# A change to a kernel

A Trainium2 kernel in Tile for eight cores. Each change is traced through the code before it is run; then its result is given, and at the end why.

## The inputs

From the reference program:

~~~python
kernel_name = 'mk_adj_resnorm_d4_adj_r2_f2558d'
~~~

The reference program's inputs, by name, type and shape, before any split over the cores:

~~~text
x: bfloat16 [4096, 128]
adj: bfloat16 [4096, 4096]
L0_gnn_W: bfloat16 [128, 128]
L0_gnn_a: bfloat16 [256, 1]
L1_gnn_gcn_w: bfloat16 [128, 128]
L1_gnn_gcn_b: bfloat16 [128]
L1_gnn_ln_g: bfloat16 [128]
L1_gnn_ln_b: bfloat16 [128]
L1_gnn_w_in: bfloat16 [128, 512]
L1_gnn_conv_w: bfloat16 [256, 4]
L1_gnn_conv_b: bfloat16 [256]
L1_gnn_w_xp: bfloat16 [256, 40]
L1_gnn_w_dt: bfloat16 [8, 256]
L1_gnn_b_dt: bfloat16 [256]
L1_gnn_A_log: bfloat16 [256, 16]
L1_gnn_D_skip: bfloat16 [256]
L1_gnn_w_out: bfloat16 [256, 128]
L2_gnn_W: bfloat16 [128, 128]
L2_gnn_b: bfloat16 [128]
L3_gnn_h0: bfloat16 [4096, 128]
L3_gnn_a: bfloat16 [256, 1]
L3_gnn_temp: bfloat16 [5]
~~~

## The kernel

This version passes the check below. Parts that the changes do not touch are left out, as marked.

~~~python
import concourse.bass as bass
from concourse import mybir
from concourse.masks import make_identity
A = mybir.AluOpType
F = mybir.ActivationFunctionType
AX = mybir.AxisListType
BF = mybir.dt.bfloat16
F32 = mybir.dt.float32
I32 = mybir.dt.int32
GROUPS = [list(range(8))]
SAFE = 18.0
def input_shard_spec():
    return {"L3_gnn_h0": (("core_a", "core_b", "hbm"), None)}
def kernel(tc, ins, outs):
    nc = tc.nc
    out = outs[0]
    x_in, adj = ins["x"], ins["adj"]
    sb = tc.sbuf_pool(name="sb", bufs=1)
    psp = tc.psum_pool(name="psp", bufs=1)
    with sb as sp, psp as pp:
        K = Kern(tc, nc, sp, pp, ins, out)
        K.run()
class Kern:
    def __init__(self, tc, nc, sp, pp, ins, out):
        self.tc, self.nc, self.sp, self.pp, self.ins, self.out = tc, nc, sp, pp, ins, out
    def sb(self, shape, dt=BF, name=None, tag=None, bufs=None):
        kw = {}
        if tag is not None:
            kw["tag"] = tag
        if bufs is not None:
            kw["bufs"] = bufs
        return self.sp.tile(shape, dt, name=name or tag, **kw)
    def ps(self, bank, shape, dt=F32, name=None, bufs=None):
        kw = {} if bufs is None else {"bufs": bufs}
        return self.pp.tile(shape, dt, name=name or bank, tag=bank, **kw)
    def gather(self, dst, src):
        tc = self.tc
        with tc.collective(replica_groups=GROUPS, shared_outs=[dst], sems=1) as cc:
            (s,) = cc.sems
            inc = cc.remote_dma_broadcast_einops(dst, src, remote_sem=s, repeat="R p f -> S p R f")
            cc.wait_inc(s, inc, acquire=[dst])
    def gathers(self, pairs):
        tc = self.tc
        with tc.collective(replica_groups=GROUPS, shared_outs=[d for d, _, _ in pairs], sems=len(pairs)) as cc:
            sems = list(cc.sems)
            incs = [cc.remote_dma_broadcast_einops(v, src, remote_sem=s, **pat) for s, (d, src, (v, pat)) in zip(sems, pairs)]
            for s, inc, (d, _, _) in zip(sems, incs, pairs):
                cc.wait_inc(s, inc, acquire=[d])
    def ag(self, dst, src):
        return (dst, src, (dst, dict(repeat="R p f -> S p R f")))
    def warm(self, bank, n):
        t = self.ps(bank, [128, 512], F32, name="warm")
        for k in range(n):
            self.nc.tensor.matmul(t[:], self.idb[:], self.mask[:, k, :], start=True, stop=True)
    def ln_stats(self, v, h, o=None):
        nc = self.nc
        st = self.sb([128, 2, 6], F32, tag="ln_st", name="ln_st", bufs=2)
        mv = self.sb([128, 2, 2], F32, tag="ln_mv", name="ln_mv", bufs=2)
        o = 2 * h if o is None else o
        for m in range(2):
            nc.vector.bn_stats(st[:, m, :], v[:, o + m, :])
        for m in range(2):
            nc.vector.bn_aggr(mv[:, m, :], st[:, m, :])
        return mv
    def ln_rstd(self, mv):
        nc = self.nc
        rs = self.sb([128, 2], F32, tag="ln_rs", name="ln_rs", bufs=2)
        nc.scalar.activation(rs[:], mv[:, :, 1], F.Ln, bias=self.eps[:])
        nc.scalar.activation(rs[:], rs[:], F.Exp, scale=-0.5)
        return rs
    def ln_shift(self, mv, rs):
        nm = self.sb([128, 2], F32, tag="ln_nm", name="ln_nm", bufs=2)
        self.nc.vector.scalar_tensor_tensor(nm[:], mv[:, :, 0], -1.0, rs[:], A.mult, A.mult)
        return nm
    def prep_rows(self, S1_ps):
        nc = self.nc
        R = self.sb([128, 512], BF, tag="R", name="R")
        nc.scalar.activation(R[:], S1_ps[:], F.Exp, scale=0.8)
        S1 = self.sb([128, 512], F32, tag="hs1", name="S1", bufs=2)
        nc.vector.tensor_copy(S1[:], S1_ps[:])
        self.am = self.sb([128, 3], F32, tag="am", name="am")
        nc.vector.tensor_reduce(self.am[:, 2:3], S1[:], AX.X, A.max, apply_absolute_value=True)
        self.R, self.S1 = R, S1
        self.colv = self.sb([128, 5, 32], F32, tag="colv", name="colv")
    def prep_cols(self, lo, hi, slot):
        nc, cv = self.nc, self.colv
        s2 = cv[:, 0, lo:hi]
        nc.scalar.activation(cv[:, 1, lo:hi], s2, F.Exp)
        nc.scalar.activation(cv[:, 2, lo:hi], s2, F.Exp, scale=0.2)
        nc.vector.tensor_scalar(cv[:, 3, lo:hi], s2, 0.8, None, A.mult)
        nc.vector.tensor_scalar(cv[:, 4, lo:hi], s2, 0.2, None, A.mult)
        nc.vector.tensor_reduce(self.am[:, slot:slot + 1], s2, AX.X, A.max, apply_absolute_value=True)
    def range_flag(self):
        return self.range_test(self.range_max())
    def range_max(self):
        nc = self.nc
        am1 = self.sb([128, 1], F32, tag="am1", name="am1")
        nc.vector.tensor_reduce(am1[:], self.am[:], AX.X, A.max)
        amT = self.ps("b7", [1, 128], F32, name="amT")
        nc.tensor.transpose(amT[:], am1[:], self.idf[:])
        return amT
    def range_test(self, amT):
        nc = self.nc
        amx = self.sb([1, 1], F32, tag="amx", name="amx")
        nc.vector.tensor_reduce(amx[:], amT[:], AX.X, A.max)
        flag = self.sb([1, 1], I32, tag="flag", name="flag")
        nc.vector.tensor_scalar(flag[:], amx[:], SAFE, None, A.is_gt)
        return flag
    def score_act(self, pt, k):
        cv = self.colv
        tmp = self.sb([128, 512], F32, tag="dA2", name="ptmp", bufs=3)
        self.nc.scalar.activation(tmp[:], self.S1[:], F.Relu, bias=cv[:, 3, k:k + 1], scale=0.8)
        self.nc.scalar.activation(pt[:, k, :], tmp[:], F.Exp, bias=cv[:, 4, k:k + 1])
    def score_dve(self, pt, k):
        cv = self.colv
        self.nc.vector.tensor_scalar(pt[:, k, :], self.R[:], cv[:, 1, k:k + 1], cv[:, 2, k:k + 1], A.mult, A.max)
    def score_mask(self, eng, pt, mview, q, lo, hi):
        if hi > lo:
            for a, b, mv in mview(q, lo, hi):
                eng.tensor_tensor(pt[:, 4 * q + a:4 * q + b, :], pt[:, 4 * q + a:4 * q + b, :], mv, A.mult)
    def safe_scores(self, pt, mview, big):
        nc = self.nc
        V = nc.vector
        s2b = lambda q: self.colv[:, 0, 4 * q:4 * q + 4].unsqueeze(2).to_broadcast([128, 4, 512])
        run = self.sb([128, 512], F32, tag="dB", name="fb_run", bufs=3)
# ... lines 126 to 131 left out
            m1 = self.sb([128, 512], F32, tag="dB", name="fb_m", bufs=3)
            V.tensor_reduce(m1[:], t[:].rearrange("p a f -> p f a"), AX.X, A.max)
            V.tensor_tensor(run[:], run[:], m1[:], A.max)
        mx = self.sb([128, 512], F32, tag="dB", name="fb_mx", bufs=3)
# ... lines 136 to 147 left out
    def safe_sums(self, out, pt, rhs, K, gram=None):
        nc = self.nc
        V, T = nc.vector, nc.tensor
# ... lines 151 to 155 left out
        ts = self.sb([128, 512], F32, tag="dB", name="fb_ts", bufs=3)
        V.tensor_copy(ts[:], tT[:])
        ds = self.sb([128, 512], F32, tag="dB", name="fb_ds", bufs=3)
# ... lines 159 to 164 left out
            qs = self.sb([128, 512], F32, tag="dB", name="fb_qs", bufs=3)
# ... lines 166 to 174 left out
    def run(self):
        tc, nc, ins = self.tc, self.nc, self.ins
        sb, ps = self.sb, self.ps
        x_in, adj = ins["x"], ins["adj"]
        nc.scalar.preload_act_table_set("natural_log_exp_and_others")
        V, S, G, T = nc.vector, nc.scalar, nc.gpsimd, nc.tensor
        ET = mybir.EngineType
        with tc.manual_schedule(engines={ET.PE, ET.Activation, ET.DVE, ET.Pool, ET.SP}):
# ... lines 183 to 208 left out
            idb = sb([128, 128], BF, name="idb")
            self.idb = idb
            ones = sb([128, 128], BF, name="ones")
            orow = sb([1, 256], BF, name="orow")
            onesm = sb([128, 128], BF, name="onesm")
            cen = sb([128, 128], BF, name="cen")
            eps = sb([128, 1], F32, name="eps")
            self.eps = eps
            one_c = sb([128, 1], F32, name="one_c")
# ... lines 218 to 220 left out
            w = {}
            def load(name, shape, ap, dt=BF, tag=None):
                t = sb(shape, dt, name="w_" + name, tag=tag)
                with nc.allow_non_contiguous_dma(reason="small"):
                    nc.sync.dma_start(t[:], ap)
                w[name] = t
                return t
# ... lines 228 to 235 left out
            load("gcn_b", [128, 1], col("L1_gnn_gcn_b"))
            load("ln_g", [128, 1], col("L1_gnn_ln_g"))
            load("ln_b", [128, 1], col("L1_gnn_ln_b"))
            load("conv_b", [1, 256], row("L1_gnn_conv_b"))
            load("b_dt", [1, 256], row("L1_gnn_b_dt"))
            load("D", [128, 2], col2("L1_gnn_D_skip"))
            alog = sb([128, 2, 2], BF, name="alog")
# ... lines 243 to 256 left out
            WT = sb([128, 128], name="WT")
# ... lines 258 to 264 left out
            s2_ps = ps("b7", [128, 32], F32, name="s2_ps")
# ... lines 266 to 297 left out
            def l0_sums(ks, ns):
                for k in ks:
                    for n in ns:
                        T.matmul(hp_ps[n // 2][:, n % 2, :], pt[:, k, n * 128:(n + 1) * 128], Wh[:, k, 0:129], start=(k == 0 and n % 2 == 0), stop=(k == 31), skip_group_check=True)
# ... lines 302 to 313 left out
            V.tensor_scalar(xm[:], xl[:], 1.0, None, A.subtract)
            selr = sb([128, 2, 128], name="selr")
            V.tensor_copy(selr[:].rearrange("a h (d n) -> a h d n", n=16), idf[:, 0:16].rearrange("a (h d) -> a h d", h=2).unsqueeze(3).to_broadcast([128, 2, 8, 16]))
            wk = sb([128, 4, 256], name="wk", tag="wk")
            for k in range(4):
                G.tensor_tensor(wk[:, k, :], w["w_in"][:, 0:256], w["conv_w"][:, 0, :, k], A.mult)
            rden = sb([128, 4], F32, tag="rden", name="rden")
            eh = sb([128, 4, 128], F32, tag="f_b", name="eh")
            hr0 = sb([128, 4, 128], F32, tag="f_a", name="hr0")
# ... lines 323 to 333 left out
            def elu(h):
                V.scalar_tensor_tensor(v0[:, sl2[h], :], hr0[:, sl2[h], :], 0.0, xm[:, sl2[h], :], A.max, A.add)
                V.scalar_tensor_tensor(v0[:, sl2[h], :], eh[:, sl2[h], :], 1.0, v0[:, sl2[h], :], A.min, A.add)
            mvs, lns = [None, None], [None, None]
            def ln_apply(v, out, h, rs):
                for m in range(2):
                    V.tensor_scalar(out[:, m, :], v[:, 2 * h + m, :], mvs[h][:, m, 0:1], rs[:, m:m + 1], A.subtract, A.mult)
# ... lines 341 to 355 left out
            Asc = sb([128, 2, 2], F32, name="Asc")
            S.activation(Asc[:], alog[:], F.Exp)
            V.tensor_scalar(Asc[:], Asc[:], -1.0, None, A.mult)
            lng = sb([128, 1], F32, name="lng")
            V.tensor_copy(lng[:], w["ln_g"][:])
            lnb = sb([128, 1], F32, name="lnb")
            V.tensor_copy(lnb[:], w["ln_b"][:])
            gcb = sb([128, 1], F32, name="gcb")
            V.tensor_copy(gcb[:], w["gcn_b"][:])
            Dsk = sb([128, 2], F32, name="Dsk")
            V.tensor_copy(Dsk[:], w["D"][:])
            wBC = sb([128, 2, 2, 8, 16], name="wBC")
            for c in range(2):
                for j in range(2):
                    V.tensor_copy(wBC[:, c, j], w["w_xp"][:, c, 8 + 16 * j:24 + 16 * j].unsqueeze(1).to_broadcast([128, 8, 16]))
            self.warm("b6", 18)
            hm = sb([128, 1], F32, name="hm")
            self.first_core_flag(hm, ones)
            co = sb([128, 5], F32, name="co")
            S.activation(co[:], w["temp"][:], F.Exp, scale=-1.0)
            V.tensor_scalar(co[:], co[:], 1.0, None, A.add)
            V.reciprocal(co[:], co[:])
# ... lines 378 to 394 left out
            def l1_agg(ch, lo, hi):
                for e in range(lo, hi):
                    gh, r_, m = order[e]
                    lw = xg1[:, gh, r_, m * 128:(m + 1) * 128]
                    k = 4 * r_ + 2 * gh + m
                    if ch == 0:
                        T.matmul(ag_ps[0][:], lw, adjX[:, k, 0:272], start=(e == 0), stop=(e == 31))
                    else:
                        T.matmul(ag_ps[1][:], lw, adjT[:, k, 256:512], start=(e == 0), stop=(e == 31))
            hn = sb([128, 520], BF, tag="hn", name="hn")
# ... lines 405 to 407 left out
            NN = (259, 256)
            a1 = two(lambda h: sb([128, 259], BF, tag="h_c", name="a1", bufs=2))
            hr = two(lambda h: sb([128, 259], BF, tag="h_a", name="hr", bufs=2))
            rsd = two(lambda h: sb([128, 259], F32, tag="rsd", name="rsd", bufs=2))
            sg = [sb([128, 2, 256], F32, tag=t, name="sg") for t in ("f_a", "f_c")]
            sp_ = [sb([128, 2, 256], F32, tag=t, name="sp_") for t in ("f_b", "sz")]
            dtu = two(lambda h: sb([128, 2, 2, 256], BF, name="dtu", tag="hC", bufs=2))
            BCs = two(lambda h: sb([128, 2, 256], BF, name="BCs", tag="BCs", bufs=2))
            P = {}
            def st_a1(h):
                S.copy(a1[h][:, 0:NN[h]], ag_ps[0][:, 13:272] if h == 0 else ag_ps[1][:])
            def st_gcn(h):
                P["h", h] = ps("b%d" % (2 + h), [128, 259], F32, name="h_ps")
                T.matmul(P["h", h][:, 0:NN[h]], w["gcn_w"][:], a1[h][:, 0:NN[h]], start=True, stop=True)
            def st_relu(h):
                V.tensor_scalar(hr[h][:, 0:NN[h]], P["h", h][:, 0:NN[h]], gcb[:], 0.0, A.add, A.max)
            def st_cen(h):
                P["c", h] = ps("b%d" % (4 + h), [128, 259], F32, name="hc_ps")
                T.matmul(P["c", h][:, 0:NN[h]], cen[:], hr[h][:, 0:NN[h]], start=True, stop=True)
            def st_sq(h):
                P["q", h] = sb([128, 259], BF, tag="h_c", name="hq", bufs=2)
                S.activation(P["q", h][:, 0:NN[h]], P["c", h][:, 0:NN[h]], F.Square)
            def st_var(h):
                P["v", h] = ps("b%d" % (2 + h), [128, 259], F32, name="var_ps")
                T.matmul(P["v", h][:, 0:NN[h]], onesm[:], P["q", h][:, 0:NN[h]], start=True, stop=True)
            def st_rstd(h):
                S.activation(rsd[h][:, 0:NN[h]], P["v", h][:, 0:NN[h]], F.Ln, bias=eps[:])
                S.activation(rsd[h][:, 0:NN[h]], rsd[h][:, 0:NN[h]], F.Exp, scale=-0.5)
            def st_hn(h):
                hv = hn[:, 259 * h:259 * h + NN[h]]
                V.tensor_tensor(hv, P["c", h][:, 0:NN[h]], rsd[h][:, 0:NN[h]], A.mult)
                V.tensor_scalar(hv, hv, lng[:], lnb[:], A.mult, A.add)
                if h == 0:
                    V.tensor_scalar(hn[:, 0:3], hn[:, 0:3], hm[:], None, A.mult)
            def st_xc(h):
                xc_ps = P["x", h] = ps("b%d" % (6 + h), [128, 2, 256], F32, name="xc_ps")
                for c in range(2):
                    T.matmul(xc_ps[:, c, :], w["conv_b"][:, c * 128:(c + 1) * 128], orow[:, 0:256], start=True, stop=False, skip_group_check=True)
                    for k in range(4):
                        T.matmul(xc_ps[:, c, :], wk[:, k, c * 128:(c + 1) * 128], hn[:, 256 * h + k:256 * h + k + 256], start=False, stop=(k == 3), skip_group_check=True)
            def st_sig(h):
                S.activation(sg[h][:], P["x", h][:], F.Exp, scale=-1.0)
                S.activation(sg[h][:], sg[h][:], F.Ln, bias=one_c[:])
                S.activation(sg[h][:], sg[h][:], F.Exp, scale=-1.0)
            def st_u(h):
                V.tensor_tensor(u[:, h], P["x", h][:], sg[h][:], A.mult)
            def st_dt(h):
                dt_ps = P["d", h] = ps("b%d" % (4 + h), [128, 2, 256], F32, name="dt_ps")
                for co_ in range(2):
                    T.matmul(dt_ps[:, co_, :], w["b_dt"][:, co_ * 128:(co_ + 1) * 128], orow[:, 0:256], start=True, stop=False, skip_group_check=True)
                    for c in range(2):
                        T.matmul(dt_ps[:, co_, :], wdtc[:, c, co_ * 128:(co_ + 1) * 128], u[:, h, c, :], start=False, stop=(c == 1), skip_group_check=True)
            def st_bc(h):
                P["b", h] = ps("b%d" % h, [128, 2, 256], F32, name="BC_ps")
                for j in range(2):
                    for c in range(2):
                        T.matmul(P["b", h][:, j, :], wBC[:, c, j].rearrange("p d n -> p (d n)"), u[:, h, c, :], start=(c == 0), stop=(c == 1))
            def st_bcs(h):
                S.copy(BCs[h][:], P["b", h][:])
            def st_sp(h):
                S.activation(sp_[h][:], P["d", h][:], F.Exp)
                S.activation(sp_[h][:], sp_[h][:], F.Ln, bias=one_c[:])
            def st_dtu(h):
                V.scalar_tensor_tensor(dtu[h][:, :, 0, :], sp_[h][:], 88.0, P["d", h][:], A.min, A.max)
                V.tensor_tensor(dtu[h][:, :, 1, :], dtu[h][:, :, 0, :], u[:, h], A.mult)
            sz = sb([128, 2, 2, 256], BF, name="sz", tag="sz2")
            uds = sb([128, 2, 2, 256], BF, name="uds", tag="uds")
            zz = [sb([128, 2, 256], F32, tag="zz", name="zz") for t in range(2)]
            def st_z(h):
                z_ps = P["z", h] = ps("b%d" % (2 + h), [128, 2, 256], F32, name="z_ps")
                for c in range(2):
                    T.matmul(z_ps[:, c, :], w["w_in"][:, 256 + c * 128:256 + (c + 1) * 128], hn[:, 3 + 256 * h:259 + 256 * h], start=True, stop=True)
            def st_zsig(h):
                S.activation(zz[h][:], P["z", h][:], F.Exp, scale=-1.0)
                S.activation(zz[h][:], zz[h][:], F.Ln, bias=one_c[:])
                S.activation(zz[h][:], zz[h][:], F.Exp, scale=-1.0)
            def st_uds(h):
                V.tensor_tensor(sz[:, h], P["z", h][:], zz[h][:], A.mult)
                for c in range(2):
                    V.tensor_scalar(uds[:, h, c, :], u[:, h, c, :], Dsk[:, c:c + 1], None, A.mult)
                V.tensor_tensor(uds[:, h], uds[:, h], sz[:, h], A.mult)
            dum = lambda n: self.warm("b1", n)
            l1_agg(0, 0, 16)
            wxT_ps = ps("b3", [8, 2, 128], BF, name="wxT_ps")
            for c in range(2):
                T.transpose(wxT_ps[:, c, :], w["w_xp"][:, c, 0:8], idb[:])
            wxT = sb([8, 2, 128], name="wxT")
            V.tensor_copy(wxT[:], wxT_ps[:])
            l1_agg(0, 16, 32)
            wdtc_ps = ps("b4", [128, 2, 256], F32, name="wdtc_ps")
            for c in range(2):
                T.matmul(wdtc_ps[:, c, :], wxT[:, c, :], w["w_dt"][:], start=True, stop=True)
# ... lines 500 to 502 left out
            wdtc = sb([128, 2, 256], name="wdtc")
            S.copy(wdtc[:], wdtc_ps[:])
            ysel = sb([128, 2, 32], name="ysel")
# ... lines 506 to 511 left out
            st_cen(0); st_sq(0)
            l1_agg(1, 16, 23)
            st_var(0); st_rstd(0)
            l1_agg(1, 23, 32)
            st_a1(1); st_hn(0); st_gcn(1); st_relu(1)
            st_xc(0); st_cen(1); st_sq(1); st_sig(0)
            st_var(1); dum(4); st_rstd(1); st_u(0); st_hn(1)
            st_dt(0); st_bc(0); st_sp(0); st_xc(1); st_bcs(0); st_dtu(0)
            st_sig(1); st_z(0); dum(4); st_u(1); st_zsig(0)
            st_dt(1); st_bc(1); st_sp(1); st_bcs(1)
            st_uds(0); st_dtu(1)
            st_z(1); st_zsig(1); st_uds(1)
            a2a = lambda h: (dtr[0:16, h], dtu[h][:].rearrange("p c q t -> p (c q t)"), (dtr[0:16, h].rearrange("a r c q t -> a r (c q t)"), dict(rearrange="R (S a) f -> S a R f")))
            bcg = lambda h, j: self.ag(BCg[j][:, h], BCs[h][:, j, :])
            self.gathers([bcg(0, 0), bcg(0, 1), a2a(0), bcg(1, 0), a2a(1), bcg(1, 1)])
            ysend = sb([64, 8, 512], BF, name="ysend", tag="xg_b")
            units = [(R, c) for R in range(8) for c in range(2)]
            on_pool = (2, 5, 7, 10, 12)
            tl = {}
            g4 = lambda t: t[:].rearrange("p g (h t) -> p g h t", h=2)
            bc = lambda R, j: BCg[j][:, :, R, :].unsqueeze(1).to_broadcast([128, 2, 2, 256])
            def prep(i):
                R, c = units[i]
                ur = sb([128, 2, 512], BF, tag="ur", name="ur", bufs=2)
                dA = sb([128, 2, 512], F32, tag="dA2", name="dA", bufs=3)
                for hh in range(2):
                    ur_ps = ps("b%d" % (2 + 2 * (i % 2) + hh), [128, 512], F32, name="ur_ps")
                    T.matmul(ur_ps[:], selr[:, hh, :], dtr[:, :, R, c, 1, :], start=True, stop=True)
                    S.copy(ur[:, hh, :], ur_ps[:])
                for hh in range(2):
                    dr_ps = ps("b%d" % hh, [128, 512], F32, name="dr_ps")
                    T.matmul(dr_ps[:], selr[:, hh, :], dtr[:, :, R, c, 0, :], start=True, stop=True)
                    S.activation(dA[:, hh, :], dr_ps[:], F.Exp, scale=Asc[:, c, hh:hh + 1])
                dB = sb([128, 2, 512], BF, tag="dB", name="dB", bufs=3)
                (V if i == 0 else G).tensor_tensor(g4(dB), g4(ur), bc(R, 0), A.mult)
                tl[i] = (dA, dB)
            def main(i):
                R, c = units[i]
                dA, dB = tl[i]
                hs = sb([128, 2, 512], BF, tag="hs%d" % c, name="hs", bufs=2)
                for hh in range(2):
                    V.tensor_tensor_scan(hs[:, hh, :], dA[:, hh, :], dB[:, hh, :], 0.0 if R == 0 else tl["h", i - 2][:, hh, 511:512], A.mult, A.add)
                tl["h", i] = hs
            def post(i):
                R, c = units[i]
                if c == 0:
                    tl["y", R] = ps("b6", [64, 512], F32, name="y_ps")
                hC = sb([128, 2, 512], BF, tag="hC", name="hC", bufs=2)
                (G if i in on_pool else V).tensor_tensor(g4(hC), g4(tl["h", i]), bc(R, 1), A.mult)
                tl["c", i] = hC
            def ysum(i):
                R, c = units[i]
                y_ps, hC = tl["y", R], tl["c", i]
                for hh in range(2):
                    T.matmul(y_ps[32 * c:32 * c + 32, :], ysel[:, hh, :], hC[:, hh, :], start=(hh == 0), stop=(hh == 1), skip_group_check=True)
                if c == 1:
                    S.copy(ysend[:, R, :], y_ps[:])
            deg_ps = ps("b7", [128, 4], F32, name="deg")
            prep(0)
            prep(1)
            for i in range(15):
                main(i)
                if i + 2 < 16:
                    prep(i + 2)
                if i < 4:
                    for k in range(32):
                        T.matmul(deg_ps[:, i:i + 1], adjT[:, k, i * 128:(i + 1) * 128], ones[:, 0:1], start=(k == 0), stop=(k == 31))
                post(i)
                if i >= 1:
                    ysum(i - 1)
            dis = sb([128, 4], F32, name="dis")
            S.activation(dis[:], deg_ps[:], F.Ln, bias=one_c[:])
            S.activation(dis[:], dis[:], F.Exp, scale=-0.5)
            dA, dB = tl[15]
            hs = sb([128, 2, 512], BF, tag="hs1", name="hs", bufs=2)
            hC = sb([128, 2, 512], BF, tag="hC", name="hC", bufs=2)
            tl["c", 15] = hC
            for hh in range(2):
                V.tensor_tensor_scan(hs[:, hh, :], dA[:, hh, :], dB[:, hh, :], tl["h", 13][:, hh, 511:512], A.mult, A.add)
                V.tensor_tensor(hC[:, hh, :].rearrange("p (h t) -> p h t", h=2), hs[:, hh, :].rearrange("p (h t) -> p h t", h=2), BCg[1][:, :, 7, :], A.mult)
            ysum(14)
            ysum(15)
            yr = sb([128, 2, 512], BF, name="yr", tag="wk")
            mo_ps = [ps("b%d" % (4 + h), [128, 2, 128], F32, name="mo_ps") for h in range(2)]
            def mo_add(h, src, first, last):
                for m in range(2):
                    for c in range(2):
                        T.matmul(mo_ps[h][:, m, :], src(c)[:, m * 128:(m + 1) * 128], w["w_out"][:, c, :], start=(first and m == 0 and c == 0), stop=(last and c == 1), skip_group_check=True)
            for h in range(2):
                mo_add(h, lambda c: uds[:, h, c, :], True, False)
                for m in range(2):
                    T.matmul(mo_ps[h][:, m, :], idb[:], x1b[h][:, m, :], start=False, stop=False, skip_group_check=True)
                    T.matmul(mo_ps[h][:, m, :], idb[:], x1l[:, 2 * h + m, :], start=False, stop=False, skip_group_check=True)
# ... lines 605 to 637 left out
            def l2_agg(ch, lo, hi):
                for e in range(lo, hi):
                    gh, r_, m = order[e]
                    T.matmul(ag2_ps[ch][:], yg[:, gh, r_, m * 128:(m + 1) * 128], adjT[:, 4 * r_ + 2 * gh + m, ch * 256:(ch + 1) * 256], start=False, stop=(e == 31), skip_group_check=True)
# ... lines 642 to 651 left out
            def l2_out(h):
                for m in range(2):
                    T.matmul(o2_ps[h][:, m, :], a2[h][:, m * 128:(m + 1) * 128], w["W2"][:], start=True, stop=True)
            def l2_ln(h):
                for m in range(2):
                    V.scalar_tensor_tensor(t2[:, 2 * h + m, :], o2_ps[h][:, m, :], dis[:, 2 * h + m:2 * h + m + 1], w["b2"][:], A.mult, A.add)
                V.scalar_tensor_tensor(v2[:, sl2[h], :], t2[:, sl2[h], :], 0.0, x2[:, sl2[h], :], A.max, A.add)
                mvs[h] = self.ln_stats(v2, h)
            def l2_pay(h):
                rs = lns[h] = self.ln_rstd(mvs[h])
                for n in (2 * h, 2 * h + 1):
                    V.scalar_tensor_tensor(xa[:, n, :], v2[:, n, :], 1.0, w["a3b"][:], A.mult, A.mult, accum_out=fr[:, n:n + 1])
                V.scalar_tensor_tensor(fr[:, sl2[h]], mvs[h][:, :, 0], nsa[:], fr[:, sl2[h]], A.mult, A.add)
                V.tensor_tensor(f2[:, sl2[h]], fr[:, sl2[h]], rs[:], A.mult)
                ln_apply(v2, pay[:, h, :, 0:128], h, rs)
                V.tensor_copy(pay[:, h, :, 130], f2[:, sl2[h]])
                V.tensor_tensor(pay[:, h, :, 131], f2[:, sl2[h]], pay[:, h, :, 130], A.subtract)
            R = sb([128, 512], BF, tag="R", name="R")
            S13_ps = ps("b5", [128, 512], F32, name="S13_ps")
            def l3_T(h):
                x3T_ps = ps("b4", [128, 2, 128], BF, name="x3T_ps")
                for m in range(2):
                    T.transpose(x3T_ps[:, m, :], pay[:, h, m, 0:128], idb[:])
                V.tensor_copy(x3T[:, 256 * h:256 * h + 256], x3T_ps[:])
                T.matmul(S13_ps[:, 256 * h:256 * h + 256], a3r[:], x3T[:, 256 * h:256 * h + 256], start=(h == 0), stop=True, skip_group_check=True)
# ... lines 677 to 697 left out
            def mv3(q, lo, hi):
                h, rp = q // 4, q % 4
                res = []
                for a in (0, 2):
                    l, u_ = max(lo, a), min(hi, a + 2)
                    if u_ > l:
                        kb = 4 * (2 * rp + a // 2) + 2 * h
                        res.append((l, u_, mask[:, kb + l - a:kb + u_ - a, :]))
                return res
# ... lines 707 to 709 left out
            def l3_agg(ks, ns):
                for k in ks:
                    for n in ns:
                        T.matmul(ag3[n // 2][:, n % 2, :], pt3[:, k, n * 128:(n + 1) * 128], pgv[:, k // 16, k % 16, 0:129], start=(k == 0 and n % 2 == 0), stop=(k == 31), skip_group_check=True)
            def l3_gram(ks):
                for k in ks:
                    for n in range(4):
                        blk = pt3[:, k, n * 128:(n + 1) * 128]
                        T.matmul(gram[:, n, :], blk, blk, start=(k == 0 and n == 0), stop=(k == 31), skip_group_check=True)
            KS = 26
            def l3_both(lo, hi):
                for k in range(lo, min(hi, KS)):
                    l3_agg((k,), range(4))
                    l3_gram((k,))
# ... lines 724 to 768 left out
            def ft_rd(h):
                V.reciprocal(rd3[:, sl2[h]].unsqueeze(2), ag3[h][:, :, 128:129])
            def ft_rs(h, first):
                V.tensor_tensor(rsn[:, sl2[h]], (sq if first else rsn)[:, sl2[h]], rd3[:, sl2[h]], A.mult)
            def ft_t(h):
                for n in (2 * h, 2 * h + 1):
                    V.scalar_tensor_tensor(fta[:, n, :], ag3[h][:, n % 2, 0:128], rd3[:, n:n + 1], x3c[:, n, :], A.mult, A.add)
            def ft_f(h):
                for n in (2 * h, 2 * h + 1):
                    V.scalar_tensor_tensor(ft[:, n, :], x3[:, n, :], rsn[:, n:n + 1], fta[:, n, :], A.mult, A.add)
            def ft_cl(h):
                V.tensor_scalar(cl[:, sl2[h], :], ft[:, sl2[h], :], -1e-6, 1e-6, A.max, A.min)
            def ft_b(h):
                V.tensor_tensor(ftb[h][:], ft[:, sl2[h], :], cl[:, sl2[h], :], A.subtract)
# ... lines 783 to 804 left out
            def pu(h, ks):
                for k in ks:
                    for m in range(2):
                        T.matmul(pu_ps[h][:, m, :], pt3[:, k, 2 * h + m::4], fg[:, k // 16, (k % 16) // 2, (k % 2) * 128:(k % 2 + 1) * 128], start=(k == 0 and m == 0), stop=(k == 31), skip_group_check=True)
# ... lines 809 to 829 left out
            for h in range(2):
                nc.sync.dma_start(self.out[:, :].rearrange("(r p n) f -> p r n f", n=4, p=128)[:, :, 2 * h:2 * h + 2, :].rearrange("p r n f -> p r (n f)"), og[:, h])
    def first_core_flag(self, hm, ones):
        nc = self.nc
        z = self.sb([128, 8], F32, name="hmrow")
        nc.vector.memset(z[:], 1.0)
        nc.vector.memset(z[:, 0:1], 0.0)
        vp = nc.vector.partition_id()
        nc.vector.tensor_copy(hm[:], z[:, bass.ds(vp, 1)])
~~~

## The check

Each version is built for the chip and then run in the instruction-level simulator with its race detector on. The run must end, and the outputs must be finite and agree with the reference within bounds. A version can fail by a data race, a semaphore race, a deadlock, NaN or inf, wrong values, a read of memory that it has not written, or a refusal by the build. The simulator fills memory that was never written with NaN and refuses most reads of bytes that still belong to an earlier tile. Tile gives a tile its slot at its first write; tiles of one tag take their slots in the order in which the code first writes them, while other ready work may be reordered; a deadlock over slots is found when the kernel is built.

## Change 1, to the kernel above

~~~diff
--- before.py
+++ after.py
@@ -209,7 +209,10 @@
             idb = sb([128, 128], BF, name="idb")
             self.idb = idb
             ones = sb([128, 128], BF, name="ones")
-            orow = sb([1, 256], BF, name="orow")
+            orow = sb([5, 256], BF, name="orow")
+            tri = sb([5, 3], F32, name="tri")
+            V.memset(tri[:], 1.0)
+            G.affine_select(out=tri[:], in_=tri[:], compare_op=A.is_ge, fill=0.0, base=-3, pattern=[[1, 3]], channel_multiplier=1)
             onesm = sb([128, 128], BF, name="onesm")
             cen = sb([128, 128], BF, name="cen")
             eps = sb([128, 1], F32, name="eps")
@@ -236,7 +239,11 @@
             load("gcn_b", [128, 1], col("L1_gnn_gcn_b"))
             load("ln_g", [128, 1], col("L1_gnn_ln_g"))
             load("ln_b", [128, 1], col("L1_gnn_ln_b"))
-            load("conv_b", [1, 256], row("L1_gnn_conv_b"))
+            cb5 = sb([5, 256], BF, name="cb5")
+            cwT = sb([4, 256], BF, name="cwT")
+            with nc.allow_non_contiguous_dma(reason="small"):
+                nc.sync.dma_start(cb5[4:5, :], row("L1_gnn_conv_b"))
+                nc.sync.dma_start(cwT[:], ins["L1_gnn_conv_w"][:, :].rearrange("d k -> k d"))
             load("b_dt", [1, 256], row("L1_gnn_b_dt"))
             load("D", [128, 2], col2("L1_gnn_D_skip"))
             alog = sb([128, 2, 2], BF, name="alog")
@@ -314,9 +321,13 @@
             V.tensor_scalar(xm[:], xl[:], 1.0, None, A.subtract)
             selr = sb([128, 2, 128], name="selr")
             V.tensor_copy(selr[:].rearrange("a h (d n) -> a h d n", n=16), idf[:, 0:16].rearrange("a (h d) -> a h d", h=2).unsqueeze(3).to_broadcast([128, 2, 8, 16]))
+            lng = sb([128, 1], F32, name="lng")
+            V.tensor_copy(lng[:], w["ln_g"][:])
+            wig = sb([128, 512], BF, name="wig", tag="ur", bufs=2)
+            S.activation(wig[:], w["w_in"][:], F.Copy, scale=lng[:])
             wk = sb([128, 4, 256], name="wk", tag="wk")
             for k in range(4):
-                G.tensor_tensor(wk[:, k, :], w["w_in"][:, 0:256], w["conv_w"][:, 0, :, k], A.mult)
+                G.tensor_tensor(wk[:, k, :], wig[:, 0:256], w["conv_w"][:, 0, :, k], A.mult)
             rden = sb([128, 4], F32, tag="rden", name="rden")
             eh = sb([128, 4, 128], F32, tag="f_b", name="eh")
             hr0 = sb([128, 4, 128], F32, tag="f_a", name="hr0")
@@ -356,14 +367,15 @@
             Asc = sb([128, 2, 2], F32, name="Asc")
             S.activation(Asc[:], alog[:], F.Exp)
             V.tensor_scalar(Asc[:], Asc[:], -1.0, None, A.mult)
-            lng = sb([128, 1], F32, name="lng")
-            V.tensor_copy(lng[:], w["ln_g"][:])
-            lnb = sb([128, 1], F32, name="lnb")
-            V.tensor_copy(lnb[:], w["ln_b"][:])
+            lb4 = sb([128, 4], BF, name="lb4")
+            V.tensor_copy(lb4[:], w["ln_b"][:].to_broadcast([128, 4]))
             gcb = sb([128, 1], F32, name="gcb")
             V.tensor_copy(gcb[:], w["gcn_b"][:])
             Dsk = sb([128, 2], F32, name="Dsk")
             V.tensor_copy(Dsk[:], w["D"][:])
+            wD = sb([128, 2, 128], BF, name="wD")
+            for c in range(2):
+                S.activation(wD[:, c, :], w["w_out"][:, c, :], F.Copy, scale=Dsk[:, c:c + 1])
             wBC = sb([128, 2, 2, 8, 16], name="wBC")
             for c in range(2):
                 for j in range(2):
@@ -371,6 +383,9 @@
             self.warm("b6", 18)
             hm = sb([128, 1], F32, name="hm")
             self.first_core_flag(hm, ones)
+            ind0 = sb([5, 256], BF, name="ind0")
+            V.memset(ind0[:], 1.0)
+            V.tensor_scalar(ind0[:, 0:3], tri[:], hm[0:5, :], None, A.max)
             co = sb([128, 5], F32, name="co")
             S.activation(co[:], w["temp"][:], F.Exp, scale=-1.0)
             V.tensor_scalar(co[:], co[:], 1.0, None, A.add)
@@ -411,7 +426,7 @@
             rsd = two(lambda h: sb([128, 259], F32, tag="rsd", name="rsd", bufs=2))
             sg = [sb([128, 2, 256], F32, tag=t, name="sg") for t in ("f_a", "f_c")]
             sp_ = [sb([128, 2, 256], F32, tag=t, name="sp_") for t in ("f_b", "sz")]
-            dtu = two(lambda h: sb([128, 2, 2, 256], BF, name="dtu", tag="hC", bufs=2))
+            dtu = two(lambda h: sb([128, 2, 2, 256], BF, name="dtu", tag="hC", bufs=3))
             BCs = two(lambda h: sb([128, 2, 256], BF, name="BCs", tag="BCs", bufs=2))
             P = {}
             def st_a1(h):
@@ -436,34 +451,40 @@
             def st_hn(h):
                 hv = hn[:, 259 * h:259 * h + NN[h]]
                 V.tensor_tensor(hv, P["c", h][:, 0:NN[h]], rsd[h][:, 0:NN[h]], A.mult)
-                V.tensor_scalar(hv, hv, lng[:], lnb[:], A.mult, A.add)
                 if h == 0:
                     V.tensor_scalar(hn[:, 0:3], hn[:, 0:3], hm[:], None, A.mult)
-            def st_xc(h):
+            def st_xb(h):
                 xc_ps = P["x", h] = ps("b%d" % (6 + h), [128, 2, 256], F32, name="xc_ps")
                 for c in range(2):
-                    T.matmul(xc_ps[:, c, :], w["conv_b"][:, c * 128:(c + 1) * 128], orow[:, 0:256], start=True, stop=False, skip_group_check=True)
-                    for k in range(4):
-                        T.matmul(xc_ps[:, c, :], wk[:, k, c * 128:(c + 1) * 128], hn[:, 256 * h + k:256 * h + k + 256], start=False, stop=(k == 3), skip_group_check=True)
-            def st_sig(h):
-                S.activation(sg[h][:], P["x", h][:], F.Exp, scale=-1.0)
-                S.activation(sg[h][:], sg[h][:], F.Ln, bias=one_c[:])
-                S.activation(sg[h][:], sg[h][:], F.Exp, scale=-1.0)
+                    T.matmul(xc_ps[:, c, :], cb5[:, c * 128:(c + 1) * 128], (ind0, orow)[h][:, 0:256], start=(c == 0), stop=False, skip_group_check=True)
+            def st_xc(h, c):
+                for k in range(4):
+                    T.matmul(P["x", h][:, c, :], wk[:, k, c * 128:(c + 1) * 128], hn[:, 256 * h + k:256 * h + k + 256], start=False, stop=(k == 3), skip_group_check=True)
+            def st_sig(h, *st):
+                for k in st:
+                    if k == 0:
+                        S.activation(sg[h][:], P["x", h][:], F.Exp, scale=-1.0)
+                    elif k == 1:
+                        S.activation(sg[h][:], sg[h][:], F.Ln, bias=one_c[:])
+                    else:
+                        S.activation(sg[h][:], sg[h][:], F.Exp, scale=-1.0)
             def st_u(h):
                 V.tensor_tensor(u[:, h], P["x", h][:], sg[h][:], A.mult)
+            def st_db(h):
+                P["d", h] = ps("b%d" % (4 + h), [128, 2, 256], F32, name="dt_ps")
+                for co_ in range(2):
+                    T.matmul(P["d", h][:, co_, :], w["b_dt"][:, co_ * 128:(co_ + 1) * 128], orow[0:1, 0:256], start=(co_ == 0), stop=False, skip_group_check=True)
             def st_dt(h):
-                dt_ps = P["d", h] = ps("b%d" % (4 + h), [128, 2, 256], F32, name="dt_ps")
                 for co_ in range(2):
-                    T.matmul(dt_ps[:, co_, :], w["b_dt"][:, co_ * 128:(co_ + 1) * 128], orow[:, 0:256], start=True, stop=False, skip_group_check=True)
                     for c in range(2):
-                        T.matmul(dt_ps[:, co_, :], wdtc[:, c, co_ * 128:(co_ + 1) * 128], u[:, h, c, :], start=False, stop=(c == 1), skip_group_check=True)
+                        T.matmul(P["d", h][:, co_, :], wdtc[:, c, co_ * 128:(co_ + 1) * 128], u[:, h, c, :], start=False, stop=(c == 1), skip_group_check=True)
             def st_bc(h):
                 P["b", h] = ps("b%d" % h, [128, 2, 256], F32, name="BC_ps")
                 for j in range(2):
                     for c in range(2):
                         T.matmul(P["b", h][:, j, :], wBC[:, c, j].rearrange("p d n -> p (d n)"), u[:, h, c, :], start=(c == 0), stop=(c == 1))
             def st_bcs(h):
-                S.copy(BCs[h][:], P["b", h][:])
+                V.tensor_copy(BCs[h][:], P["b", h][:])
             def st_sp(h):
                 S.activation(sp_[h][:], P["d", h][:], F.Exp)
                 S.activation(sp_[h][:], sp_[h][:], F.Ln, bias=one_c[:])
@@ -474,18 +495,22 @@
             uds = sb([128, 2, 2, 256], BF, name="uds", tag="uds")
             zz = [sb([128, 2, 256], F32, tag="zz", name="zz") for t in range(2)]
             def st_z(h):
-                z_ps = P["z", h] = ps("b%d" % (2 + h), [128, 2, 256], F32, name="z_ps")
+                z_ps = P["z", h] = ps("b%d" % (2, 7)[h], [128, 2, 256], F32, name="z_ps")
                 for c in range(2):
-                    T.matmul(z_ps[:, c, :], w["w_in"][:, 256 + c * 128:256 + (c + 1) * 128], hn[:, 3 + 256 * h:259 + 256 * h], start=True, stop=True)
-            def st_zsig(h):
-                S.activation(zz[h][:], P["z", h][:], F.Exp, scale=-1.0)
-                S.activation(zz[h][:], zz[h][:], F.Ln, bias=one_c[:])
-                S.activation(zz[h][:], zz[h][:], F.Exp, scale=-1.0)
-            def st_uds(h):
+                    T.matmul(z_ps[:, c, :], zb[:, c * 128:(c + 1) * 128], orow[0:1, 0:256], start=(c == 0), stop=False, skip_group_check=True)
+                    T.matmul(z_ps[:, c, :], wig[:, 256 + c * 128:256 + (c + 1) * 128], hn[:, 3 + 256 * h:259 + 256 * h], start=False, stop=True, skip_group_check=True)
+            def st_zsig(h, *st):
+                for k in st:
+                    if k == 0:
+                        S.activation(zz[h][:], P["z", h][:], F.Exp, scale=-1.0)
+                    elif k == 1:
+                        S.activation(zz[h][:], zz[h][:], F.Ln, bias=one_c[:])
+                    else:
+                        S.activation(zz[h][:], zz[h][:], F.Exp, scale=-1.0)
+            def st_sz(h):
                 V.tensor_tensor(sz[:, h], P["z", h][:], zz[h][:], A.mult)
-                for c in range(2):
-                    V.tensor_scalar(uds[:, h, c, :], u[:, h, c, :], Dsk[:, c:c + 1], None, A.mult)
-                V.tensor_tensor(uds[:, h], uds[:, h], sz[:, h], A.mult)
+            def st_uds(h, e):
+                e.tensor_tensor(uds[:, h], u[:, h], sz[:, h], A.mult)
             dum = lambda n: self.warm("b1", n)
             l1_agg(0, 0, 16)
             wxT_ps = ps("b3", [8, 2, 128], BF, name="wxT_ps")
@@ -493,6 +518,11 @@
                 T.transpose(wxT_ps[:, c, :], w["w_xp"][:, c, 0:8], idb[:])
             wxT = sb([8, 2, 128], name="wxT")
             V.tensor_copy(wxT[:], wxT_ps[:])
+            bw_ps = ps("b6", [4, 512], F32, name="bw_ps")
+            T.matmul(bw_ps[:], lb4[:], w["w_in"][:], start=True, stop=True)
+            V.tensor_tensor(cb5[0:4, :], cwT[:], bw_ps[:, 0:256], A.mult)
+            zb = sb([1, 256], BF, name="zb")
+            V.tensor_copy(zb[:], bw_ps[0:1, 256:512])
             l1_agg(0, 16, 32)
             wdtc_ps = ps("b4", [128, 2, 256], F32, name="wdtc_ps")
             for c in range(2):
@@ -512,93 +542,110 @@
             st_cen(0); st_sq(0)
             l1_agg(1, 16, 23)
             st_var(0); st_rstd(0)
+            st_xb(0)
             l1_agg(1, 23, 32)
-            st_a1(1); st_hn(0); st_gcn(1); st_relu(1)
-            st_xc(0); st_cen(1); st_sq(1); st_sig(0)
-            st_var(1); dum(4); st_rstd(1); st_u(0); st_hn(1)
-            st_dt(0); st_bc(0); st_sp(0); st_xc(1); st_bcs(0); st_dtu(0)
-            st_sig(1); st_z(0); dum(4); st_u(1); st_zsig(0)
-            st_dt(1); st_bc(1); st_sp(1); st_bcs(1)
-            st_uds(0); st_dtu(1)
-            st_z(1); st_zsig(1); st_uds(1)
+            st_a1(1); st_hn(0); st_xb(1); st_gcn(1); st_relu(1)
+            st_db(0); st_xc(0, 0); st_cen(1); st_sq(1); st_xc(0, 1)
+            st_sig(0, 0); st_var(1); st_rstd(1); st_sig(0, 1, 2); st_hn(1)
+            st_z(0); dum(3); st_u(0)
+            st_zsig(0, 0)
+            st_xc(1, 0); st_xc(1, 1); st_sig(1, 0); st_db(1)
+            st_dt(0); st_bc(0); st_bcs(0)
+            st_sig(1, 1, 2); st_u(1); st_sp(0); st_dtu(0)
+            st_dt(1); st_bc(1); st_bcs(1); st_zsig(0, 1)
+            st_sp(1); st_dtu(1)
+            st_zsig(0, 2); st_z(1); st_sz(0); st_uds(0, V)
             a2a = lambda h: (dtr[0:16, h], dtu[h][:].rearrange("p c q t -> p (c q t)"), (dtr[0:16, h].rearrange("a r c q t -> a r (c q t)"), dict(rearrange="R (S a) f -> S a R f")))
             bcg = lambda h, j: self.ag(BCg[j][:, h], BCs[h][:, j, :])
-            self.gathers([bcg(0, 0), bcg(0, 1), a2a(0), bcg(1, 0), a2a(1), bcg(1, 1)])
+            self.gathers([bcg(0, 0), a2a(0), bcg(1, 0), a2a(1), bcg(0, 1), bcg(1, 1)])
             ysend = sb([64, 8, 512], BF, name="ysend", tag="xg_b")
-            units = [(R, c) for R in range(8) for c in range(2)]
-            on_pool = (2, 5, 7, 10, 12)
-            tl = {}
-            g4 = lambda t: t[:].rearrange("p g (h t) -> p g h t", h=2)
-            bc = lambda R, j: BCg[j][:, :, R, :].unsqueeze(1).to_broadcast([128, 2, 2, 256])
+            units = [(0, c, h) for h in range(2) for c in range(2)] + [(R, c, None) for R in range(1, 8) for c in range(2)]
+            NU = len(units)
+            on_pool = ((1, 0), (2, 1), (3, 1), (5, 0), (6, 0))
+            tl, last = {}, [None, None]
+            hv4 = lambda t, h: t[:].rearrange("p g (h t) -> p g h t", h=(2 if h is None else 1))
+            hsel = lambda h: slice(0, 2) if h is None else slice(h, h + 1)
+            bc = lambda R, j, h: BCg[j][:, hsel(h), R, :].unsqueeze(1).to_broadcast([128, 2, 2 if h is None else 1, 256])
+            NT = lambda h: 512 if h is None else 256
             def prep(i):
-                R, c = units[i]
-                ur = sb([128, 2, 512], BF, tag="ur", name="ur", bufs=2)
-                dA = sb([128, 2, 512], F32, tag="dA2", name="dA", bufs=3)
+                R, c, h = units[i]
+                ur = sb([128, 2, NT(h)], BF, tag="ur", name="ur", bufs=2)
+                dA = sb([128, 2, NT(h)], F32, tag="dA2", name="dA", bufs=3)
                 for hh in range(2):
-                    ur_ps = ps("b%d" % (2 + 2 * (i % 2) + hh), [128, 512], F32, name="ur_ps")
-                    T.matmul(ur_ps[:], selr[:, hh, :], dtr[:, :, R, c, 1, :], start=True, stop=True)
+                    ur_ps = ps("b%d" % (4 - 2 * (i % 2) + hh), [128, NT(h)], F32, name="ur_ps")
+                    T.matmul(ur_ps[:], selr[:, hh, :], dtr[:, hsel(h), R, c, 1, :], start=True, stop=True)
                     S.copy(ur[:, hh, :], ur_ps[:])
                 for hh in range(2):
-                    dr_ps = ps("b%d" % hh, [128, 512], F32, name="dr_ps")
-                    T.matmul(dr_ps[:], selr[:, hh, :], dtr[:, :, R, c, 0, :], start=True, stop=True)
+                    dr_ps = ps("b%d" % hh, [128, NT(h)], F32, name="dr_ps")
+                    T.matmul(dr_ps[:], selr[:, hh, :], dtr[:, hsel(h), R, c, 0, :], start=True, stop=True)
                     S.activation(dA[:, hh, :], dr_ps[:], F.Exp, scale=Asc[:, c, hh:hh + 1])
-                dB = sb([128, 2, 512], BF, tag="dB", name="dB", bufs=3)
-                (V if i == 0 else G).tensor_tensor(g4(dB), g4(ur), bc(R, 0), A.mult)
+                dB = sb([128, 2, NT(h)], BF, tag="dB", name="dB", bufs=3)
+                (V if i < 4 else G).tensor_tensor(hv4(dB, h), hv4(ur, h), bc(R, 0, h), A.mult)
                 tl[i] = (dA, dB)
             def main(i):
-                R, c = units[i]
+                R, c, h = units[i]
                 dA, dB = tl[i]
-                hs = sb([128, 2, 512], BF, tag="hs%d" % c, name="hs", bufs=2)
+                hs = sb([128, 2, NT(h)], BF, tag="hs%d" % c, name="hs", bufs=2)
                 for hh in range(2):
-                    V.tensor_tensor_scan(hs[:, hh, :], dA[:, hh, :], dB[:, hh, :], 0.0 if R == 0 else tl["h", i - 2][:, hh, 511:512], A.mult, A.add)
+                    V.tensor_tensor_scan(hs[:, hh, :], dA[:, hh, :], dB[:, hh, :], 0.0 if last[c] is None else last[c][:, hh], A.mult, A.add)
+                last[c] = hs[:, :, NT(h) - 1:NT(h)]
                 tl["h", i] = hs
             def post(i):
-                R, c = units[i]
-                if c == 0:
-                    tl["y", R] = ps("b6", [64, 512], F32, name="y_ps")
-                hC = sb([128, 2, 512], BF, tag="hC", name="hC", bufs=2)
-                (G if i in on_pool else V).tensor_tensor(g4(hC), g4(tl["h", i]), bc(R, 1), A.mult)
+                R, c, h = units[i]
+                if c == 0 and not h:
+                    tl["y", R] = ps("b7" if R in (3, 5, 7) else "b6", [64, 512], F32, name="y_ps")
+                hC = sb([128, 2, NT(h)], BF, tag="hC", name="hC", bufs=3)
+                (G if (R, c) in on_pool else V).tensor_tensor(hv4(hC, h), hv4(tl["h", i], h), bc(R, 1, h), A.mult)
                 tl["c", i] = hC
             def ysum(i):
-                R, c = units[i]
+                R, c, h = units[i]
                 y_ps, hC = tl["y", R], tl["c", i]
+                o = 256 * (h or 0)
                 for hh in range(2):
-                    T.matmul(y_ps[32 * c:32 * c + 32, :], ysel[:, hh, :], hC[:, hh, :], start=(hh == 0), stop=(hh == 1), skip_group_check=True)
-                if c == 1:
+                    T.matmul(y_ps[32 * c:32 * c + 32, o:o + NT(h)], ysel[:, hh, :], hC[:, hh, :], start=(hh == 0), stop=(hh == 1), skip_group_check=True)
+                if c == 1 and h != 0:
                     S.copy(ysend[:, R, :], y_ps[:])
-            deg_ps = ps("b7", [128, 4], F32, name="deg")
             prep(0)
             prep(1)
-            for i in range(15):
+            st_zsig(1, 0, 1, 2)
+            for i in range(NU - 1):
                 main(i)
-                if i + 2 < 16:
+                if i + 2 < NU:
                     prep(i + 2)
-                if i < 4:
+                if i == 1:
+                    st_sz(1)
+                if 4 <= i < 8:
+                    n = i - 4
+                    if n == 0:
+                        deg_ps = ps("b7", [128, 4], F32, name="deg")
                     for k in range(32):
-                        T.matmul(deg_ps[:, i:i + 1], adjT[:, k, i * 128:(i + 1) * 128], ones[:, 0:1], start=(k == 0), stop=(k == 31))
+                        T.matmul(deg_ps[:, n:n + 1], adjT[:, k, n * 128:(n + 1) * 128], ones[:, 0:1], start=(k == 0), stop=(k == 31))
                 post(i)
-                if i >= 1:
-                    ysum(i - 1)
-            dis = sb([128, 4], F32, name="dis")
-            S.activation(dis[:], deg_ps[:], F.Ln, bias=one_c[:])
-            S.activation(dis[:], dis[:], F.Exp, scale=-0.5)
-            dA, dB = tl[15]
+                if i == 8:
+                    dis = sb([128, 4], F32, name="dis")
+                    S.activation(dis[:], deg_ps[:], F.Ln, bias=one_c[:])
+                    S.activation(dis[:], dis[:], F.Exp, scale=-0.5)
+                if i >= 2:
+                    ysum(i - 2)
+            st_uds(1, G)
+            dA, dB = tl[NU - 1]
             hs = sb([128, 2, 512], BF, tag="hs1", name="hs", bufs=2)
-            hC = sb([128, 2, 512], BF, tag="hC", name="hC", bufs=2)
-            tl["c", 15] = hC
+            hC = sb([128, 2, 512], BF, tag="hC", name="hC", bufs=3)
+            tl["c", NU - 1] = hC
             for hh in range(2):
-                V.tensor_tensor_scan(hs[:, hh, :], dA[:, hh, :], dB[:, hh, :], tl["h", 13][:, hh, 511:512], A.mult, A.add)
+                V.tensor_tensor_scan(hs[:, hh, :], dA[:, hh, :], dB[:, hh, :], last[1][:, hh], A.mult, A.add)
                 V.tensor_tensor(hC[:, hh, :].rearrange("p (h t) -> p h t", h=2), hs[:, hh, :].rearrange("p (h t) -> p h t", h=2), BCg[1][:, :, 7, :], A.mult)
-            ysum(14)
-            ysum(15)
+            ysum(NU - 3)
+            ysum(NU - 2)
+            ysum(NU - 1)
             yr = sb([128, 2, 512], BF, name="yr", tag="wk")
             mo_ps = [ps("b%d" % (4 + h), [128, 2, 128], F32, name="mo_ps") for h in range(2)]
-            def mo_add(h, src, first, last):
+            def mo_add(h, src, first, last, wo=w["w_out"]):
                 for m in range(2):
                     for c in range(2):
-                        T.matmul(mo_ps[h][:, m, :], src(c)[:, m * 128:(m + 1) * 128], w["w_out"][:, c, :], start=(first and m == 0 and c == 0), stop=(last and c == 1), skip_group_check=True)
-            for h in range(2):
-                mo_add(h, lambda c: uds[:, h, c, :], True, False)
+                        T.matmul(mo_ps[h][:, m, :], src(c)[:, m * 128:(m + 1) * 128], wo[:, c, :], start=(first and m == 0 and c == 0), stop=(last and c == 1), skip_group_check=True)
+            for h in range(2):
+                mo_add(h, lambda c: uds[:, h, c, :], True, False, wD)
                 for m in range(2):
                     T.matmul(mo_ps[h][:, m, :], idb[:], x1b[h][:, m, :], start=False, stop=False, skip_group_check=True)
                     T.matmul(mo_ps[h][:, m, :], idb[:], x1l[:, 2 * h + m, :], start=False, stop=False, skip_group_check=True)
~~~

### Trace

1. The diff, hunk by hunk.
- Constants: `orow` grows to [5,256]; `tri` [5,3] gets a memset and an `affine_select`.
- Loads: `w["conv_b"]` goes; `cb5` row 4 and `cwT` [4,256] come by DMA.
- `lng` moves up; `wig` (tag "ur") is `w_in` scaled by `lng`; `wk` is built from it.
- `lnb` goes; `lb4` and `wD` come; `ind0` [5,256] follows `hm`.
- Tag "hC" goes from 2 to 3 bufs.
- Stages: `st_xb`, `st_db` split off biases; `st_z(1)` moves to b7; `st_bcs` moves to VectorE; `st_uds` drops `Dsk`.
- `bw_ps` in b6 fills `cb5[0:4]` and `zb`.
- New stage order, gather order, 18 units, y banks b6/b7, `ysum` two units late, `mo_add` with `wD`.

2. Does the folded affine keep the values? `tri[p,j]` keeps 1 where -3+p+j >= 0. Row 0 is 0,0,0; row 1 is 0,0,1; row 3 is 0,1,1; row 4 is 1,1,1. Tap k at output t reads `hn` column t+k, and columns 0..2 are the halo, so k+t >= 3 is exactly the unmasked case. `A.max` with `hm` (0 on core 0, 1 elsewhere) gives all ones on the others. `bw_ps` has four equal rows `ln_b @ w_in`; `cb5[k] = cwT[k] * bw_ps[k,0:256]` is tap k's share of the bias. For h=1 `orow` supplies ones. `zb` restores z's bias. `wD` row d holds `Dsk*w_out`, matching `uds = u*sz`. The algebra closes.

3. Who writes the new operands? `cb5[4:5]` by DMA, `cb5[0:4]` by VectorE after the `bw_ps` matmul, both before `st_xb(0)`. That VectorE instruction has one PSUM input, `bw_ps`; the Trainium skill limits VectorE to one tensor input from PSUM, so it is legal. `bw_ps` is 512 fp32 columns, one bank. `ind0[:, 0:3]` follows its memset and `hm`. `zb` is written before `st_z(0)`. `orow`'s memset and the loads of `w_in`, `w_out` and `conv_w` are in left-out lines, so they are not judged. `wig` and `wD` take an SBUF [128,1] scale, a form ScalarE takes.

4. PSUM bits in `st_xb` and `st_z`. `start=(c == 0)` clears the bank; c=1 with start False meets clear bits and overwrites; later taps accumulate. In z: zb c=0 starts, wig c=0 adds, zb c=1 overwrites, wig c=1 adds. The Trainium skill's first idiom for groups sharing a bank is this one, with disjoint columns. `st_db` matches: both `co_` halves are seeded, then c=0,1 add. No second start reaches these banks before their readers.

5. Bank reuse before the scan. b6: warm, `bw_ps`, `xc_ps[0]` after the `cb5` and `zb` reads, `y_ps`. b4: `hc_ps[0]`, then `dt_ps[0]` after `st_hn(0)`, written earlier. b5: `hc_ps[1]`, then `dt_ps[1]` after `st_hn(1)`. b2: `var_ps[0]`, then `z_ps[0]` after `st_rstd(0)`. b7: `xc_ps[1]`, then `z_ps[1]` after `st_u(1)`, whose inputs `st_sig(1, 1, 2)` come earlier. Every release precedes the next first write in code order.

6. Tag "zz" has one slot for two tiles. Does splitting the sigmoid make zz[1] start before zz[0] is read? `zz[0]` is last read by `st_sz(0)`, before `prep(0)`; `zz[1]` is first written in `st_zsig(1, 0, 1, 2)` after `prep(1)`. ScalarE waits there for VectorE's `st_sz(0)`, whose input `st_zsig(0, 2)` is earlier on ScalarE. No cycle.

7. Tag "ur", two slots: wig slot 0, ur(0) slot 1, ur(1) slot 0. wig's last readers are the `wk` products and `st_z(1)`, before `prep(1)`. ur(2) takes slot 1 after dB(0), which VectorE issues in `prep(0)`. Closed.

8. Tag "hC", three slots: dtu0=0, dtu1=1, hC(0)=2, hC(1)=0 after the a2a send, hC(2)=1, hC(3)=2. hC(3) needs `ysum(0)`, issued at i=2. At i=10 hC(10) needs `ysum(7)`, issued at i=9. hC(17) needs hC(14), and `ysum(14)` is issued at i=16. All three "hC" calls shown say bufs=3. With two slots the delay would have locked; with three it does not.

9. The scan by hand. NU = 4 + 14 = 18; the loop runs i=0..16. Unit 0 is (0,0,0), unit 2 is (0,0,1), unit 4 is (1,0,None), unit 17 is (7,1,None). `last[0]` after unit 0 is column 255, unit 2 starts from it, unit 4 from unit 2's column 255, unit 6 from unit 4's column 511. Unit 17 reads `last[1]` from unit 15. Time order within a core is h=0 then h=1. Views for h=0 are [128,2,1,256] on both sides of `hv4` and `bc`; for None [128,2,2,256].

10. `y_ps`. R=0 is made at i=0 (`not h` is true for 0, false for 1). Unit 2's start clears bits of quadrant 0, including columns 0..255, but not data, and those sums are finished; nothing accumulates there again. The copy comes at `ysum(3)`, i=5; R=1's first write is `ysum(4)` at i=6. b7: `z_ps[1]` last read by `st_sz(1)` at i=1, `deg_ps` from i=4 to 7, read at i=8, R=3 first written at i=12. The tail runs `ysum` 15, 16, 17 once each.

11. Loop banks: even i b4/b5, odd i b2/b3, dr b0/b1. `prep(1)` in b2 waits `st_sz(0)`, b3 waits `st_rstd(1)`; both earlier. On Pool, `prep(i+2)` precedes `post(i)`; unit 4's hC waits for `main(4)`, whose dB(4) was issued on Pool at i=2. dB(0..3) are VectorE's. No queue waits on its own later instruction.

12. `u`, `uds` are now read up to `st_uds(1, G)` after the loop, and `sz` at least that far. All are SBUF operands, legal for Pool. The tag of `u` is in a left-out line, so whether a loop tile shares it cannot be tested. The gathers keep one semaphore per pair and only change order; sources and acquires stay matched by the zip.

13. Space: about 4 KiB net growth (hC 2 KiB, the rest small rows). The total cannot be formed.

14. No printed line fails. The riskiest new access is hC(i) over hC(i-3) with the delayed `ysum`, closed by `bufs=3` and `if i >= 2: ysum(i - 2)`. Remaining risk lies in unseen space, `u`'s tag and builder checks. The forecast is a pass.

Verdict before the run: it passes the check (chance of passing: 80 in 100).

### Result

The version passed the check.

## Why change 1 passed

A near version deadlocked:

~~~text
concourse.bass_interp.DeadlockException: Deadlock detected!
Tile ur_ps_1071 (needed by I-1072, InstMatmult from kernel.py::575) is waiting for a slot of tag 'b3' of pool 'psp' (bufs=1); all of that tag's slots are held by z_ps_1025.
If the tiles on a line above must be live at the same time, raise bufs= for their tag or give some of them another tag.
Core 0, ins I-1073, InstTensorCopy from kernel.py::576 deadlocked waiting for instruction I-1072, InstMatmult from kernel.py::575 to complete in instruction I-1073
Core 0, ins I-1075, InstMatmult from kernel.py::579 deadlocked waiting for instruction I-1072, InstMatmult from kernel.py::575 to start in instruction I-1075
[cut]
~~~

From that version to this one (the hunks that bear on the fault; 7 others are left out):

~~~diff
--- before.py
+++ after.py
@@ -493,5 +496,5 @@
             zz = [sb([128, 2, 256], F32, tag="zz", name="zz") for t in range(2)]
             def st_z(h):
-                z_ps = P["z", h] = ps("b%d" % (2 + h), [128, 2, 256], F32, name="z_ps")
+                z_ps = P["z", h] = ps("b%d" % (2, 7)[h], [128, 2, 256], F32, name="z_ps")
                 for c in range(2):
                     T.matmul(z_ps[:, c, :], zb[:, c * 128:(c + 1) * 128], orow[0:1, 0:256], start=(c == 0), stop=False, skip_group_check=True)
@@ -615,32 +615,36 @@
                 if i == 1:
                     st_sz(1)
-                    st_uds(1, G)
                 if 4 <= i < 8:
                     n = i - 4
+                    if n == 0:
+                        deg_ps = ps("b7", [128, 4], F32, name="deg")
                     for k in range(32):
                         T.matmul(deg_ps[:, n:n + 1], adjT[:, k, n * 128:(n + 1) * 128], ones[:, 0:1], start=(k == 0), stop=(k == 31))
                 post(i)
-                if i >= 1:
-                    ysum(i - 1)
-            dis = sb([128, 4], F32, name="dis")
-            S.activation(dis[:], deg_ps[:], F.Ln, bias=one_c[:])
-            S.activation(dis[:], dis[:], F.Exp, scale=-0.5)
+                if i == 8:
+                    dis = sb([128, 4], F32, name="dis")
+                    S.activation(dis[:], deg_ps[:], F.Ln, bias=one_c[:])
+                    S.activation(dis[:], dis[:], F.Exp, scale=-0.5)
+                if i >= 2:
+                    ysum(i - 2)
+            st_uds(1, G)
             dA, dB = tl[NU - 1]
             hs = sb([128, 2, 512], BF, tag="hs1", name="hs", bufs=2)
-            hC = sb([128, 2, 512], BF, tag="hC", name="hC", bufs=2)
+            hC = sb([128, 2, 512], BF, tag="hC", name="hC", bufs=3)
             tl["c", NU - 1] = hC
             for hh in range(2):
                 V.tensor_tensor_scan(hs[:, hh, :], dA[:, hh, :], dB[:, hh, :], last[1][:, hh], A.mult, A.add)
                 V.tensor_tensor(hC[:, hh, :].rearrange("p (h t) -> p h t", h=2), hs[:, hh, :].rearrange("p (h t) -> p h t", h=2), BCg[1][:, :, 7, :], A.mult)
+            ysum(NU - 3)
             ysum(NU - 2)
             ysum(NU - 1)
             yr = sb([128, 2, 512], BF, name="yr", tag="wk")
             mo_ps = [ps("b%d" % (4 + h), [128, 2, 128], F32, name="mo_ps") for h in range(2)]
-            def mo_add(h, src, first, last):
+            def mo_add(h, src, first, last, wo=w["w_out"]):
                 for m in range(2):
                     for c in range(2):
-                        T.matmul(mo_ps[h][:, m, :], src(c)[:, m * 128:(m + 1) * 128], w["w_out"][:, c, :], start=(first and m == 0 and c == 0), stop=(last and c == 1), skip_group_check=True)
-            for h in range(2):
-                mo_add(h, lambda c: uds[:, h, c, :], True, False)
+                        T.matmul(mo_ps[h][:, m, :], src(c)[:, m * 128:(m + 1) * 128], wo[:, c, :], start=(first and m == 0 and c == 0), stop=(last and c == 1), skip_group_check=True)
+            for h in range(2):
+                mo_add(h, lambda c: uds[:, h, c, :], True, False, wD)
                 for m in range(2):
                     T.matmul(mo_ps[h][:, m, :], idb[:], x1b[h][:, m, :], start=False, stop=False, skip_group_check=True)
~~~

The place that the near version breaks is the bank of `z_ps` for h=1. Its readers come late: `st_zsig(1, 0, 1, 2)` is issued after `prep(1)`, and `st_sz(1)` only at `if i == 1:`, after `main(1)`. `prep(1)` writes `ur_ps` with `"b%d" % (4 - 2 * (i % 2) + hh)`, so it takes b2 and b3.

The near version had `"b%d" % (2 + h)`, so `z_ps` for h=1 sat in b3. The message names the pair: `ur_ps_1071` waits for tag 'b3', held by `z_ps_1025`. I-1073, the copy out of that `ur_ps`, waits for I-1072. ScalarE issues that copy before `st_zsig(1, 0, 1, 2)`. So the slot needs readers that stand behind an instruction needing the slot. `st_sz(1)` on VectorE also stands behind `main(1)`, which needs `prep(1)`.

`(2, 7)[h]` breaks the cycle. b3's earlier tile, `var_ps` for h=1, is finished by `st_rstd(1)`. In b7, `st_u(1)` has read `xc_ps` before `st_z(1)`, and `deg_ps` is first written at i=4, after `st_sz(1)`.

The rule comes from the message and the code: a bufs=1 tag must be freed by readers that do not stand behind the next writer. The near version deadlocked, so the comparison says nothing of a chip.

The trace in hindsight. The forecast was right. Steps 5, 10 and 11 decided it: `z_ps` for h=1 is in b7, and b3 waits only for `st_rstd(1)`.

Step 2, "row 3 is 0,1,1": row 3 gives 0, 1, 2, so 1,1,1; 0,1,1 is row 2. Step 8, "With two slots the delay would have locked": hC(2) would need `ysum(0)`, which TensorE reaches without waiting for `post(2)`; no cycle follows from the code (not run). Step 10, "R=3 first written at i=12": R=3 is units 8 and 9, so `ysum(8)` writes at i=10, still after the read at i=8.

Step 12 lists `uds` as read up to `st_uds(1, G)`: that call writes `uds`, and `mo_add` reads it afterwards.

Steps 3, 12 and 13 left the `orow` memset, `u`'s tag and the space open; the pass settles these for the check.

To carry over. When a reader of a single-slot PSUM tile is moved behind a loop's first `prep` calls, list each bank those calls write and check that every reader of its previous tile is issued, on its own engine, before anything that depends on the new tile.
